# A change to a kernel

A Trainium2 kernel in raw Bass. Each change is traced through the code before it is run; then its result is given, and at the end why.

## The inputs

The reference program's inputs, by name, type and shape:

~~~text
x: float32 [8, 256, 512]
ctx_2048: float32 [8, 256, 512]
g_xattn: float32 [1]
g_ffn: float32 [1]
L0_xattn_Wq: float32 [256, 256]
L0_xattn_bq: float32 [256]
L0_xattn_Wk: float32 [256, 256]
L0_xattn_bk: float32 [256]
L0_xattn_Wv: float32 [256, 256]
L0_xattn_bv: float32 [256]
L0_xattn_Wo: float32 [256, 256]
L0_xattn_bo: float32 [256]
L0_ffn_gate_w: float32 [12, 512]
L0_ffn_w1: float32 [12, 320, 512]
L0_ffn_w2: float32 [12, 512, 320]
L0_ffn_w3: float32 [12, 320, 512]
~~~

## The kernel

This version passes the check below. Parts that the changes do not touch are left out, as marked.

~~~python
from contextlib import ExitStack
import concourse.bass as bass
from concourse import mybir
ALU = mybir.AluOpType
ACT = mybir.ActivationFunctionType
AX_X = mybir.AxisListType.X
F32 = mybir.dt.float32
F16 = mybir.dt.float16
I32 = mybir.dt.int32
U32 = mybir.dt.uint32
U16 = mybir.dt.uint16
P = 128
EPS = 1e-5
class At:
    def __init__(self, i, mul, add):
        self.i, self.mul, self.add = i, mul, add
    def value(self, k=1, c=0):
        if self.i is None:
            return k * self.add + c
        return self.i * (k * self.mul) + (k * self.add + c)
    def before(self, n):
        return At(self.i, self.mul, self.add - n)
def wait(eng, sem, at, k, c=0, alone=None):
    if at.i is None and k * at.add + c <= 0:
        return
    assert k * at.add + c > 0, "a wait against nothing in a loop's first round"
    value = at.value(k, c)
    if alone is not None and at.i is not None:
        value = eng.to_reg(value)
        eng.wait_ge(alone, 1)
    eng.wait_ge(sem, value)
class Signals:
    def __init__(self, sem):
# ... lines 34 to 61 left out
        self.top = sem("top")
        self.turned = sem("turned")
        self.shift = sem("shift")
        self.shst = sem("shst")
        self.shld = sem("shld")
def flamingo_kernel(nc, x, ctx_in, g_xattn, g_ffn, WqT, bq, WkT, bk, WvT, bv, WoT, bo, gateT, wall, out):
    B, C, T = x.shape
    H, DK = 16, C // 16
    CT, TT = C // P, T // P
    NE = gateT.shape[1]
    WCOL = wall.shape[2]
    FT = 3
    F = (WCOL - FT * T) // (2 * TT)
    assert -(-F // P) == FT
    FL = F - (FT - 1) * P
    TOP = 2
    TOK = B * C
    NT = TOK // P
    TILES = (TOP * TOK + NE * (P - 1)) // P
    SCALE = DK ** -0.5
    ZW = H * T // P
    G = H // 2
    SHIFT = 64.0
    PARTS = 3
    GROUPS, GH = H // 4, 4
    RING = 4
    UM = H * TT // 2
    Z_LEAST, Z_MOST = 1e-20, 1e30
    HOT = TOP * NT // 4
    LO = 2048.0
    TR = 4
    LAG = 2
    PIECES = 4
    EB = 4
    HB = 2 * (FT - 1) + 1
    assert 2 * FL == P
    W2 = TT * 2 * F
    WS, HS = 256.0, 16.0
    WQ = WCOL // 4
    q_dram = nc.dram_tensor("q_parts", [2, C, T], F16).ap()
    k_dram = nc.dram_tensor("k_parts", [2, C, T], F16).ap()
    z_dram = nc.dram_tensor("inverse_sums", [GH, GROUPS, T], F32).ap()
    shift_dram = nc.dram_tensor("shift_rows", [H, T], F16).ap()
    xn_dram = nc.dram_tensor("tokens_normed", [TOK, 2 * T], F16).ap()
    w_dram = nc.dram_tensor("weight_parts", [NE, P, 2, WCOL], F16).ap()
    x_v = x.rearrange("b (m p) t -> b p m t", p=P)
    c_v = ctx_in.rearrange("b (m p) t -> b p m t", p=P)
    out_v = out[0:TOK].rearrange("(b m p) t -> b p m t", b=B, p=P)
    top = ExitStack()
    with top:
        def sb(name, shape, dt=F32, stack=top):
            return stack.enter_context(nc.sbuf_tensor(name, shape, dt))
        def sem(name):
            return top.enter_context(nc.semaphore(name))
        res = sb("residual", [P, NT * T])
        ident = sb("ident", [P, P])
        ident16 = sb("ident16", [P, P], F16)
        ones = sb("ones", [P, P])
        below = sb("below", [P, P])
        gate = sb("gate", [P, TT, NE])
        lgT = sb("lgT", [NE, C])
        logits = sb("logits", [P, NT * NE])
        rows = sb("rows", [1, 2 * C + 2])
        cols = sb("cols", [P, 4 * CT + 5])
        ok = sb("ok", [P, ZW])
        ok_min = sb("ok_min", [P, 1])
        bad = sb("bad", [P, 1], U16)
        maxima = sb("maxima", [P, H * TT])
        shift_t = sb("shift_t", [H * TT, P], F16)
# ... lines 131 to 141 left out
        Q = [sb(f"Q{i}", [P, G, T], F16, att) for i in range(2)]
        K = [sb(f"K{i}", [P, G, T], F16, att) for i in range(2)]
        V = [sb(f"V{i}", [P, TT, H, 2 * DK], F32, att) for i in range(2)]
# ... lines 145 to 175 left out
        W = sb("W", [P, EB * 2 * WCOL], F16)
# ... lines 177 to 186 left out
        upto_et = sb("upto_et", [P, NE * NT])
        prev_et = sb("prev_et", [P, NE * NT])
        tot_f = sb("tot_f", [P, NE])
        tot_i = sb("tot_i", [P, NE], I32)
        ntl_i = sb("ntl_i", [P, NE], I32)
        ntl = sb("ntl", [P, NE])
        endt = sb("endt", [P, NE])
        startt = sb("startt", [P, NE])
        slot_e = sb("slot_e", [P, NT, NE])
        slot_m = sb("slot_m", [P, TOP, NT, NE])
        slot_f = sb("slot_f", [P, TOP * NT])
        slot_i = sb("slot_i", [P, TOP * NT], I32)
        til_i = sb("til_i", [P, TOP * NT], I32)
        row_i = sb("row_i", [P, TOP * NT], I32)
        til_f = sb("til_f", [P, TOP * NT])
        row_f = sb("row_f", [P, TOP * NT])
        row_hot = sb("row_hot", [P, TOP * NT, P], F16)
        til_tok = sb("til_tok", [P, TOP * NT, 2, TILES], F16)
        til_w = sb("til_w", [P, TOP * NT, 2, TILES], F16)
        w_hi = sb("w_hi", [P, TOP * NT], F16)
        w_rest = sb("w_rest", [P, TOP * NT])
        w_lo = sb("w_lo", [P, TOP * NT], F16)
        slot_tok = sb("slot_tok", [P, TILES], U32)
        slot_out = sb("slot_out", [P, TILES], U32)
        slot_w = sb("slot_w", [P, TILES])
        slot_pad = sb("slot_pad", [P, TILES])
        spare = sb("spare", [P, 2])
        le = sb("le", [P, TILES, NE])
        et_f = sb("et_f", [P, TILES])
        table = sb("table", [P, TILES + NE], U16)
        xg = [sb(f"xg{i}", [P, 2 * T], F16) for i in range(TR)]
        xT = [sb(f"xT{i}", [P, 2 * TT, P], F16) for i in range(2)]
        act1 = [sb(f"act1_{i}", [P, F]) for i in range(2)]
        hh = [sb(f"hh{i}", [P, F]) for i in range(2)]
        hs = [sb(f"hs{i}", [P, 2 * F], F16) for i in range(2)]
        hT = [sb(f"hT{i}", [P, HB, P], F16) for i in range(2)]
        yo = [sb(f"yo{i}", [P, T]) for i in range(TR)]
        S = [top.enter_context(nc.psum_tensor(f"S{i}", [P, 2 * T], F32)) for i in range(2)]
        O = [top.enter_context(nc.psum_tensor(f"O{i}", [P, T], F32)) for i in range(2)]
        MA = top.enter_context(nc.psum_tensor("MA", [P, T], F32))
        MC = top.enter_context(nc.psum_tensor("MC", [P, T], F32))
        h1_ps, h3_ps = S[0][:, 0:F], S[0][:, T:T + F]
        xt_ps, ht_ps = S[1][:, 0:T].bitcast(F16), S[1][:, T:2 * T].bitcast(F16)
        y_ps = O[0]
        bq_c, bk_c, bo_c = (cols[:, n * CT:(n + 1) * CT] for n in range(3))
        bog_c = cols[:, 3 * CT:4 * CT]
        tg_c = cols[:, 4 * CT:4 * CT + 2]
        tgs_c = cols[:, 4 * CT + 4:4 * CT + 5]
        bv_r = rows[:, 0:C]
        g_r = rows[:, 2 * C:2 * C + 2]
        fast = Signals(lambda name: sem("f_" + name))
        slow = Signals(lambda name: sem("g_" + name))
        s_okall = sem("s_okall")
        s_oksum = sem("s_oksum")
        s_bad = sem("s_bad")
        s_rows = [sem(f"s_rows{i}") for i in range(2)]
        s_done = sem("s_done")
        def both_runs(eng, attention):
            attention(eng, fast, False)
            eng.wait_ge(s_bad, 1)
            with eng.If(eng.value_load(bad[0:1, 0:1], min_val=0, max_val=1) > 0):
                attention(eng, slow, True)
        NCONST2 = 3 + 3 + 1
# ... lines 250 to 263 left out
        A_USES = {n: k for k, n in enumerate(("k0", "k1", "q0", "q1", "v0", "v1"))}
        C_USES = {n: k for k, n in enumerate(("o0", "o1", "t0", "t1", "lg", "lt"))}
        NA, NCU = len(A_USES), len(C_USES)
        EXTRA = {3: "k0", 4: "k1", 5: "q0", 7: "q1", 8: "o0", 9: "v0", 10: "o1", 11: "v1", 12: "t0", 13: "t1",
                 14: "lg", 15: "lt"}
        ON_AT, XN2_AT, SPLIT_AT = 6, 11, 6
        OZ = 16 * 4 * GH
        VS = GROUPS * TT
        def quarters(t):
            if t.i is None and t.add == 0:
                steps, experts = (4, 8, 11, 12), (0,)
            elif t.i is None and t.add == 1:
                steps, experts = (0, 2, 4, 6, 8, 10, 12, 14), (1, 2)
            elif t.i is None and t.add == B:
                steps, experts = (0, 2, 4, 6, 8, 10, 12, 13), (NE - 3, NE - 2)
            elif t.i is None and t.add == B + 1:
                steps, experts = (7, 7), (NE - 1,)
            else:
                steps, experts = (0, 5, 9, 12), (t.before(-1),)
            experts = [e if isinstance(e, At) else At(None, 0, e) for e in experts]
            return [(v, experts[n // 4], n % 4) for n, v in enumerate(steps)]
        def slots(eng, slot):
            slot(eng, At(None, 0, 0), 0, True, False, False)
            slot(eng, At(None, 0, 1), 1, True, True, False)
            with eng.Fori(0, (B - 2) // 2) as i:
                slot(eng, At(i, 2, 2), 0, True, True, True)
                slot(eng, At(i, 2, 3), 1, True, True, True)
            slot(eng, At(None, 0, B), 0, False, True, True)
            slot(eng, At(None, 0, B + 1), 1, False, False, True)
# ... lines 293 to 296 left out
        s_tok = sem("s_tok")
        s_table = sem("s_table")
        s_wr = sem("s_wr")
        s_wf = [sem(f"s_wf{i}") for i in range(2)]
        s_whi, s_wlo = sem("s_whi"), sem("s_wlo")
        s_wst = [sem(f"s_wst{i}") for i in range(2)]
        s_hi = sem("s_hi")
        s_lo = sem("s_lo")
        s_xg = [sem(f"s_xg{i}") for i in range(TR)]
        s_xt = sem("s_xt")
        s_xT = sem("s_xT")
        s_h1 = sem("s_h1")
        s_h = sem("s_h")
        s_silu = sem("s_silu")
        s_hh = sem("s_hh")
        s_ht = sem("s_ht")
        s_hT = sem("s_hT")
        s_y = sem("s_y")
        s_yo = sem("s_yo")
        def tiles(eng, step):
            first = TR - 1
            rounds = (TILES - first - 1) // TR
            for n in range(first):
                step(eng, At(None, 0, n), n)
            with eng.Fori(0, rounds) as i:
                for n in range(first, first + TR):
                    step(eng, At(i, TR, n), n)
            for n in range(first + rounds * TR, TILES):
                step(eng, At(None, 0, n), n)
        def load_expert(eng, e):
            flat = w_dram[e].rearrange("p h n -> p (h n)")
            step = 2 * WCOL // PIECES
            for n in range(PIECES):
                at = (e % EB) * 2 * WCOL + n * step
                eng.dma_start(W[:, at:at + step], flat[:, n * step:(n + 1) * step]).then_inc(s_wr, 16)
        s_add = sem("s_add")
        s_landed = sem("s_landed")
        s_stored = sem("s_stored")
        s_spare = sem("s_spare")
        ranks, hots = [0], []
        block = top.enter_context(nc.Block())
        @block.sync
        def _(sp):
            sp.dma_start(w4[:, 0, :, :], WkT.rearrange("(k p) n -> p k n", p=P)).then_inc(s_const, 16)
            def attention(sp, g, guard):
                sp.sem_inc(g.oz, 16)
                sp.sem_inc(g.xnst, 16)
                def load_batch(b, par):
                    sp.dma_start(ctx_sb[par][:, :, :],
                                 c_v[bass.ds(b.value(), 1)].rearrange("b p m t -> p (b m) t")).then_inc(g.xc, 16)
                    sp.dma_start(res[:, bass.ds(b.value(CT * T), CT * T)].rearrange("p (m t) -> p m t", m=CT),
                                 x_v[bass.ds(b.value(), 1)].rearrange("b p m t -> p (b m) t")).then_inc(g.xc, 16)
                def slot(sp, t, par, a, b_, c):
                    if b_ and guard:
                        bb = t.before(1)
                        wait(sp, g.shld, bb, 32, 0, s_bog)
                        wait(sp, g.shift, bb, 1, 1, s_bog)
                        sp.dma_start(shift_dram.rearrange("h (n p) -> (h n) p", p=P), shift_t[:, :])\
                            .then_inc(g.shst, 16)
                        wait(sp, g.shst, bb, 16, 16, s_bog)
                        for s in range(2):
                            row = 64 * s + PARTS * DK
                            sp.dma_start(Q[1 - par][row:row + 1, :, :],
                                         shift_dram.rearrange("(a g s) t -> s a g t", s=2, a=1)[s]).then_inc(g.shld, 16)
                    if a:
                        wait(sp, g.xc, t, 32, 0, s_bog)
                        wait(sp, g.a_free, t, NA, -NA)
                        load_batch(t, par)
# ... lines 365 to 411 left out
            both_runs(sp, attention)
            sp.sem_inc(s_stored, 1)
            sp.wait_ge(s_pool_c, 5)
            for n in range(TT):
# ... lines 416 to 418 left out
            for e in range(EB // 2, NE):
                if e == EB:
                    sp.wait_ge(s_table, 2)
                if e >= EB:
                    end = sp.value_load(table[0:1, TILES + e - EB:TILES + e - EB + 1], min_val=1,
                                        max_val=TILES + 1)
                    sp.wait_ge(s_y, end)
                if e == NE - 1:
                    for n in range(2):
                        sp.wait_ge(s_wst[n], 16 * 2 * NE)
                sp.wait_ge(s_wr, 16 * PIECES * e)
                load_expert(sp, e)
            sp.wait_ge(s_wr, 16 * PIECES * NE)
        @block.gpsimd
        def _(pool):
# ... lines 434 to 453 left out
                def lo_part(b, parts, f, hi, lo):
                    wait(pool, hi, b, 1, 1)
                    pool.tensor_tensor(parts[:, 1], f[:, :, :], parts[:, 0], ALU.subtract).then_inc(lo, 1)
                def slot(pool, t, par, a, b_, c):
                    if a:
                        pool.wait_ge(s_pool_c, 5)
                        lo_part(t, cs, ctx_sb[par], g.ch, g.cl)
                        wait(pool, g.mv, t, CT, CT, s_pool_c)
                        pool.tensor_scalar(veps[:, :], mv[:, :, 1], EPS, None, ALU.add).then_inc(g.veps, 1)
                        wait(pool, g.veps, t, 1, 1)
                        pool.tensor_tensor(rstd[:, :], veps[:, :], neg_half[:, :], ALU.pow).then_inc(g.rstd, 1)
                        lo_part(t, xs, xn, g.xh, g.xl)
                        lo_part(t, ks, kf, g.kh, g.kl)
                    if c:
                        lo_part(t.before(2), os_, on, g.oh, g.ol)
                    if a:
                        lo_part(t, qs, qf, g.qh, g.ql)
                    if c:
                        bc = t.before(2)
                        wait(pool, g.mv2, bc, CT, CT, s_pool_c)
                        pool.tensor_scalar(veps2[:, :], mv2[:, :, 1], EPS, None, ALU.add).then_inc(g.veps2, 1)
                        wait(pool, g.veps2, bc, 1, 1)
                        pool.tensor_tensor(rstd2[:, :], veps2[:, :], neg_half[:, :], ALU.pow).then_inc(g.rstd2, 1)
                        wait(pool, g.x2h, bc, 1, 1)
                        pool.tensor_tensor(xs2[:, 1], xn2[:, :, :], xs2[:, 0], ALU.subtract).then_inc(g.x2l, 1)
                slots(pool, slot)
            both_runs(pool, attention)
            pool.wait_ge(s_hot, 1)
            for n, values in enumerate((w_hi, w_lo)):
                pool.tensor_tensor(til_w[:, :, n, :], til_tok[:, :, 0, :],
                                   values[:, :].unsqueeze(2).to_broadcast([P, TOP * NT, TILES]), ALU.mult)\
                    .then_inc(s_tilw, 1)
            pool.sem_inc(s_landed, TR)
            pool.wait_ge(s_tok, 1)
            def gather(j):
                if j >= TR:
                    pool.wait_ge(s_xt, j - TR + 1)
                pool.indirect_dma_start(out=xg[j % TR][:, :], out_offset=None, in_=xn_dram[:, :],
                                        in_offset=bass.IndirectOffsetOnAxis(ap=slot_tok[:, j:j + 1], axis=0))\
                    .then_inc(s_xg[j % TR], 16)
            def add(j):
                pool.wait_ge(s_yo, j + 1)
                if j >= 1:
                    pool.wait_ge(s_add, 16 * j)
                    pool.sem_inc(s_landed, 1)
                pool.indirect_dma_start(out=out[:, :],
                                        out_offset=bass.IndirectOffsetOnAxis(ap=slot_out[:, j:j + 1], axis=0),
                                        in_=yo[j % TR][:, :], in_offset=None, compute_op=ALU.add)\
                    .then_inc(s_add, 16)
            for j in range(TR):
                gather(j)
            pool.wait_ge(s_tok, 2)
            pool.wait_ge(s_spare, 16 * TT)
            pool.wait_ge(s_stored, 1)
            for j in range(TILES + LAG):
                if j + TR < TILES:
                    gather(j + TR)
                if j >= LAG:
                    add(j - LAG)
            pool.wait_ge(s_add, 16 * TILES)
        @block.scalar
        def _(act):
            act.dma_start(bv_r, bv.rearrange("(a n) -> a n", a=1)).then_inc(s_rowc, 16)
            for n, g_ in enumerate((g_xattn, g_ffn)):
                act.dma_start(g_r[:, n:n + 1], g_.rearrange("(a n) -> a n", a=1)).then_inc(s_rowc, 16)
            for dst, src in ((bq_c, bq), (bk_c, bk), (bo_c, bo)):
                act.dma_start(dst, src).then_inc(s_const2, 16)
            for n, src in enumerate((WqT, WvT, WoT)):
                act.dma_start(w4[:, n + 1, :, :], src.rearrange("(k p) n -> p k n", p=P)).then_inc(s_const2, 16)
            act.dma_start(gate[:, :, :], gateT.rearrange("(k p) n -> p k n", p=P)).then_inc(s_const2, 16)
            act.wait_ge(s_bias, 2)
            act.activation(tg_c, cols[:, 4 * CT + 2:4 * CT + 4], ACT.Tanh).then_inc(s_tanh, 1)
            def shift_rows(stacks, factor):
                for r0 in (64 * s + 32 for s in range(2)):
                    act.activation(stacks[0][r0:r0 + 32, :, :].rearrange("p g t -> p (g t)"),
                                   ones[r0:r0 + 32, 0:1].to_broadcast([32, G * T]), ACT.Copy, scale=factor)\
                        .then_inc(s_rows[0], 1)
            def load_quarter(e, c):
                act.dma_start(wf[c % 2][:, :], wall[bass.ds(e.value(), 1), :, c * WQ:(c + 1) * WQ]
                              .rearrange("e p n -> p (e n)")).then_inc(s_wf[c % 2], 16)
            def store_quarter(e, c):
                wait(act, s_wlo, e, 4, c + 1, s_bias)
                act.dma_start(w_dram[bass.ds(e.value(), 1), :, :, c * WQ:(c + 1) * WQ]
                              .rearrange("e p h n -> p (e h) n"), wp[c % 2][:, :, :]).then_inc(s_wst[c % 2], 16)
                e, c = (e, c + 2) if c < 2 else (e.before(-1), c - 2)
                if e.i is not None or e.add < NE:
                    load_quarter(e, c)
            def attention(act, g, guard):
                if not guard:
                    act.wait_ge(g.xc, 32)
# ... lines 544 to 547 left out
                def slot(act, t, par, a, b_, c):
                    splits = [] if guard else quarters(t)
                    if not b_:
                        for _, e, c in splits:
# ... lines 552 to 554 left out
                    for u in range(2 * VS):
# ... lines 556 to 558 left out
                        for v, e, c in splits:
                            if u == 2 * min(v + 2, VS - 1) + 1:
                                store_quarter(e, c)
                slots(act, slot)
# ... lines 563 to 567 left out
            for e in range(EB // 2):
                if e >= 1:
                    act.wait_ge(s_wr, 16 * PIECES * e)
                load_expert(act, e)
            act.wait_ge(s_wexp, 1)
            act.activation(el[:, :], dl[:, :], ACT.Exp).then_inc(s_wexp, 1)
            act.activation(warm[:, :], ones[:, 0:1], ACT.Silu)
            def gate_tile(act, j, n):
                wait(act, s_h1, j, 1, 1)
                if n >= 2:
                    wait(act, s_hh, j, 1, -1)
                act.activation(act1[n % 2][:, :], h1_ps, ACT.Silu, scale=1.0 / WS).then_inc(s_silu, 1)
            def hi_part(act, j, n):
                wait(act, s_hh, j, 1, 1)
                if n >= 2:
                    wait(act, s_ht, j, 1, -1)
                act.activation(hs[n % 2][:, 0:F], hh[n % 2][:, :], ACT.Copy).then_inc(s_hi, 1)
            def weigh(act, j, n):
                wait(act, s_y, j, 1, 2)
                wait(act, s_landed, j, 1, 1)
                act.activation(yo[n % TR][:, :], y_ps[:, :], ACT.Copy, scale=slot_w[:, bass.ds(j.value(), 1)])\
                    .then_inc(s_yo, 1)
            def step(act, j, n):
                gate_tile(act, j, n)
                hi_part(act, j, n)
                if n >= 1:
                    weigh(act, j.before(1), n - 1)
                if j.i is None and 1 <= j.add <= 2:
                    store_quarter(At(None, 0, NE - 1), j.add + 1)
# ... lines 597 to 600 left out
        def _(dve):
            def split_projections(ns):
                for n in ns:
                    dve.tensor_scalar(w4s[:, 0, n], w4[:, n], WS, None, ALU.mult).then_inc(s_w4, 1)
                    dve.wait_ge(s_w4, 2 * n + 1)
                    dve.scalar_tensor_tensor(out=w4s[:, 1, n], in0=w4[:, n], scalar=WS, in1=w4s[:, 0, n],
                                             op0=ALU.mult, op1=ALU.subtract).then_inc(s_w4, 1)
            dve.wait_ge(s_const, 16)
            split_projections((0,))
# ... lines 610 to 613 left out
            def done(ins):
                steps[0] += 1
                ins.then_inc(s_r, 1)
                return steps[0]
            def then(n):
                dve.wait_ge(s_r, n)
            def best(sem_best, n0, n1):
                for n in range(n0, n1):
                    dve.max(top8[:, n, :], logits[:, n * NE:(n + 1) * NE]).then_inc(sem_best, 1)
                dve.wait_ge(sem_best, n1 - n0)
                for n in range(n0, n1):
                    dve.max_index(idx8[:, n, :], top8[:, n, :], logits[:, n * NE:(n + 1) * NE]).then_inc(sem_best, 1)
                dve.wait_ge(sem_best, 2 * (n1 - n0))
            def split_quarter(e, c):
                wait(dve, s_wf[c % 2], e, 16 * 2, 16 * (c // 2 + 1), s_tanh)
                wait(dve, s_wst[c % 2], e, 16 * 2, 16 * (c // 2), s_tanh)
                dve.tensor_scalar(wp[c % 2][:, 0], wf[c % 2][:, :], WS, None, ALU.mult).then_inc(s_whi, 1)
                wait(dve, s_whi, e, 4, c + 1)
                dve.scalar_tensor_tensor(out=wp[c % 2][:, 1], in0=wf[c % 2][:, :], scalar=WS,
                                         in1=wp[c % 2][:, 0], op0=ALU.mult, op1=ALU.subtract).then_inc(s_wlo, 1)
            def attention(dve, g, guard):
                dve.sem_inc(g.c_free, 1)
# ... lines 636 to 639 left out
                def rest(b, m, n=1):
                    return res[:, bass.ds(b.value(CT * T, m * T), n * T)]
                def slot(dve, t, par, a, b_, c):
                    bb, bc = t.before(1), t.before(2)
                    if b_ and guard:
                        wait(dve, g.turned, bb, 1)
                        for u in range(UM):
                            wait(dve, g.raw, bb, UM, u + 1)
                            dve.tensor_reduce(maxima[:, 2 * u:2 * u + 2],
                                              S[u % 2][:, :].rearrange("p (n t) -> p n t", n=2), AX_X, ALU.max)\
                                .then_inc(g.top, 1)
                        wait(dve, g.turned, bb, 1, 1)
                        wait(dve, g.shst, bb, 16)
                        dve.tensor_scalar(shift_t[:, :], O[0][0:H * TT, 0:P], -1.0 / SHIFT, None, ALU.mult)\
# ... lines 654 to 662 left out
                    if c:
                        wait(dve, g.zl, bc, 16, 16)
                        if not guard:
                            for n, (bound, op) in enumerate(((Z_LEAST, ALU.is_ge), (Z_MOST, ALU.is_le))):
                                wait(dve, g.ok, bc, 2, 1 + n)
                                dve.scalar_tensor_tensor(out=ok[:, :], in0=zl[:, :], scalar=bound,
                                                         in1=ok[:, :], op0=op, op1=ALU.mult).then_inc(g.ok, 1)
                        dve.reciprocal(zr[:, :], zl[:, :]).then_inc(g.rz, 1)
                        if not (a or b_) and not guard:
                            dve.wait_ge(g.ok, 2 * B + 1)
                            dve.tensor_reduce(ok_min[:, :], ok[:, :], AX_X, ALU.min).then_inc(s_okall, 1)
                            dve.wait_ge(s_oksum, 1)
                            dve.tensor_scalar(bad[:, :], MC[:, 0:1], P - 0.5, None, ALU.is_lt).then_inc(s_bad, 1)
# ... lines 676 to 687 left out
                    for v in range(VS):
# ... lines 689 to 693 left out
                        if t.i is None and t.add == 0 and not guard and v == SPLIT_AT:
                            split_projections((2, 3))
                            dve.wait_ge(s_tanh, 1)
                            dve.tensor_scalar(bog_c, bo_c, tg_c[:, 0:1], None, ALU.mult).then_inc(s_bog, 1)
                            dve.tensor_scalar(tgs_c, tg_c[:, 0:1], 1.0 / WS, None, ALU.mult).then_inc(s_bog, 1)
                            dve.wait_ge(s_bog, 2)
                        if t.i is None and t.add == 0 and not guard and v == 2:
                            dve.wait_ge(s_const2, 16 * NCONST2)
                            split_projections((1,))
                        if a and v == 2:
                            wait(dve, g.rstd, t, 1, 1)
                            wait(dve, g.xl, t, 1)
                            for m in range(CT):
                                dve.tensor_scalar(xn[:, m, :], rest(t, m), mv[:, m, 0:1], rstd[:, m:m + 1],
                                                  ALU.subtract, ALU.mult).then_inc(g.xn, 1)
                            wait(dve, g.xn, t, CT, CT)
                            dve.tensor_copy(xs[:, 0], xn[:, :, :]).then_inc(g.xh, 1)
                        if c and v == ON_AT:
                            wait(dve, g.oz, bc, OZ, OZ + 16)
                            wait(dve, g.ol, bc, 1, 1)
                            if a:
                                wait(dve, g.kl, t, 1, 1)
                            dve.tensor_tensor(on[:, :, :], oc[:, :, :], zc[:, :, :], ALU.mult).then_inc(g.on, 1)
                            wait(dve, g.on, bc, 1, 2)
                            dve.tensor_copy(os_[:, 0], on[:, :, :]).then_inc(g.oh, 1)
# ... lines 719 to 743 left out
                        if c and what in C_USES:
                            wait(dve, g.c_full, bc, NCU, C_USES[what] + 1)
                            if what[0] == "o":
                                m = int(what[1])
                                wait(dve, g.xb, bc, CT, m + 1)
                                dve.scalar_tensor_tensor(out=rest(bc, m), in0=MC[:, :], scalar=tgs_c,
                                                         in1=rest(bc, m), op0=ALU.mult, op1=ALU.add).then_inc(g.c_free, 1)
                            elif what[0] == "t":
                                dve.tensor_copy(xT2[:, int(what[1]), :], MC[:, :]).then_inc(g.c_free, 1)
# ... lines 753 to 764 left out
                        if c and v == XN2_AT:
                            wait(dve, g.rstd2, bc, 1, 1)
                            wait(dve, g.xnst, bc, 16, 16)
                            for m in range(CT):
                                dve.tensor_scalar(xn2[:, m, :], rest(bc, m), mv2[:, m, 0:1], rstd2[:, m:m + 1],
                                                  ALU.subtract, ALU.mult).then_inc(g.xn2, 1)
                            wait(dve, g.xn2, bc, CT, CT)
                            dve.tensor_copy(xs2[:, 0], xn2[:, :, :]).then_inc(g.x2h, 1)
# ... lines 773 to 783 left out
            both_runs(dve, attention)
            dve.sem_inc(s_done, 1)
            dve.wait_ge(s_done, 2)
            best(s_best, NT - CT, NT)
            dve.tensor_tensor(dl[:, :], top8[:, :, 1], top8[:, :, 0], ALU.subtract).then_inc(s_wexp, 1)
            last = done(dve.tensor_copy(idxf[:, :, :], idx8[:, :, 0:TOP].rearrange("p n k -> p k n")))
            then(last)
            dve.wait_ge(s_num, 6)
            e_row = iota_f[:, 0:NE].unsqueeze(1).to_broadcast([P, NT, NE])
            for k in range(TOP):
                last = done(dve.tensor_tensor(onehot[:, k], e_row, idxf[:, k].unsqueeze(2).to_broadcast([P, NT, NE]),
                                              ALU.is_equal))
            then(last)
            ranks[0] = done(dve.tensor_tensor(picks[:, :, :], onehot[:, 0], onehot[:, 1], ALU.add))
            dve.wait_ge(s_wexp, 2)
            last = done(dve.tensor_scalar(el1[:, :], el[:, :], 1.0, None, ALU.add))
            then(last)
            last = done(dve.reciprocal(cw[:, 0], el1[:, :]))
            then(last)
            last = done(dve.tensor_tensor(cw[:, 1], cw[:, 0], el[:, :], ALU.mult))
            then(last)
            last = done(dve.tensor_scalar(cwg[:, :, :], cw[:, :, :], tg_c[:, 1:2], None, ALU.mult))
            then(last)
            last = done(dve.tensor_copy(w_hi[:, :], cwg[:, :, :].rearrange("p k n -> p (k n)")))
            then(last)
            last = done(dve.tensor_tensor(w_rest[:, :], cwg[:, :, :].rearrange("p k n -> p (k n)"), w_hi[:, :],
                                          ALU.subtract))
            then(last)
            last = done(dve.tensor_scalar(w_lo[:, :], w_rest[:, :], LO, None, ALU.mult))
            for n, sign in enumerate((-1.0, 1.0)):
                last = done(dve.tensor_scalar(spare[:, n:n + 1], tok_f[:, 0:1], float(TOK), sign, ALU.add, ALU.mult))
            dve.wait_ge(s_rank, 1)
            last = done(dve.tensor_copy(count_et[:, :].rearrange("p (e n) -> p e n", e=NE),
                                        MC[:, 0:NT * NE].rearrange("p (n e) -> p e n", e=NE)))
            then(last)
            last = done(dve.tensor_tensor_scan(upto_et[:, :], keep_et[:, :], count_et[:, :], 0.0, ALU.mult, ALU.add))
            then(last)
            last = done(dve.tensor_tensor(prev_et[:, :], upto_et[:, :], count_et[:, :], ALU.subtract))
            last = done(dve.tensor_scalar(tot_f[:, :], upto_et[:, NT - 1::NT], float(P - 1), None, ALU.add))
            then(last)
            last = done(dve.tensor_copy(tot_i[:, :], tot_f[:, :]))
            then(last)
            last = done(dve.tensor_scalar(ntl_i[:, :], tot_i[:, :], 7, None, ALU.logical_shift_right))
            then(last)
            last = done(dve.tensor_copy(ntl[:, :], ntl_i[:, :]))
            then(last)
            last = done(dve.tensor_tensor_scan(endt[:, :], ones[:, 0:NE], ntl[:, :], 0.0, ALU.mult, ALU.add))
            then(last)
            last = done(dve.tensor_tensor(startt[:, :], endt[:, :], ntl[:, :], ALU.subtract))
            then(last)
            last = done(dve.scalar_tensor_tensor(
                out=prev_et[:, :].rearrange("p (e n) -> p e n", e=NE),
                in0=startt[:, :].unsqueeze(2).to_broadcast([P, NE, NT]), scalar=float(P),
                in1=prev_et[:, :].rearrange("p (e n) -> p e n", e=NE), op0=ALU.mult, op1=ALU.add))
            then(last)
            last = done(dve.tensor_tensor(slot_e[:, :, :], MA[:, 0:NT * NE].rearrange("p (n e) -> p n e", e=NE),
                                          prev_et[:, :].rearrange("p (e n) -> p n e", e=NE), ALU.add))
            then(last)
            for k in range(TOP):
                last = done(dve.tensor_tensor(slot_m[:, k], onehot[:, k], slot_e[:, :, :], ALU.mult))
            then(last)
            last = done(dve.tensor_reduce(slot_f[:, :], slot_m[:, :, :, :].rearrange("p k n e -> p (k n) e"), AX_X,
                                          ALU.add))
            then(last)
            last = done(dve.tensor_copy(slot_i[:, :], slot_f[:, :]))
            then(last)
            last = done(dve.tensor_scalar(til_i[:, :], slot_i[:, :], 7, None, ALU.logical_shift_right))
            last = done(dve.tensor_scalar(row_i[:, :], slot_i[:, :], P - 1, None, ALU.bitwise_and))
            then(last)
            last = done(dve.tensor_copy(til_f[:, :], til_i[:, :]))
            last = done(dve.tensor_copy(row_f[:, :], row_i[:, :]))
            then(last)
            PAIRS = TOP * NT
            last = done(dve.tensor_tensor(til_tok[:, :, 0, :], iota_f[:, 0:TILES].unsqueeze(1).to_broadcast([P, PAIRS, TILES]),
                                          til_f[:, :].unsqueeze(2).to_broadcast([P, PAIRS, TILES]), ALU.is_equal))
            then(last)
            dve.sem_inc(s_hot, 1)
            last = done(dve.tensor_tensor(til_tok[:, :, 1, :], til_tok[:, :, 0, :],
                                          tok_f[:, :].unsqueeze(2).to_broadcast([P, PAIRS, TILES]), ALU.mult))
            for n in range(0, PAIRS, HOT):
                hots.append(done(dve.tensor_tensor(
                    row_hot[:, n:n + HOT, :], iota_f[:, :].unsqueeze(1).to_broadcast([P, HOT, P]),
                    row_f[:, n:n + HOT].unsqueeze(2).to_broadcast([P, HOT, P]), ALU.is_equal)))
            dve.wait_ge(s_tab, 1)
            tab = MC[:, 0:2 * TILES].rearrange("p (k n) -> p k n", k=2)
            dve.tensor_copy(slot_tok[:, :], tab[:, 1]).then_inc(s_tok, 1)
            last = done(dve.tensor_scalar(slot_pad[:, :], tab[:, 0], spare[:, 0:1], spare[:, 1:2], ALU.mult, ALU.add))
            then(last)
            dve.tensor_tensor(slot_out[:, :], tab[:, 1], slot_pad[:, :], ALU.add).then_inc(s_tok, 1)
            last = done(dve.tensor_tensor(le[:, :, :], endt[:, :].unsqueeze(1).to_broadcast([P, TILES, NE]),
                                          iota_f[:, 0:TILES].unsqueeze(2).to_broadcast([P, TILES, NE]), ALU.is_le))
            then(last)
            last = done(dve.tensor_reduce(et_f[:, :], le[:, :, :], AX_X, ALU.add))
            then(last)
            last = done(dve.tensor_scalar(et_f[:, :], et_f[:, :], float(NE - 1), None, ALU.min))
            then(last)
            dve.tensor_scalar(table[:, TILES:TILES + NE], endt[:, :], 1.0, None, ALU.add).then_inc(s_table, 1)
            dve.tensor_scalar(table[:, 0:TILES], et_f[:, :], 1.0, 16.0 * PIECES, ALU.add, ALU.mult).then_inc(s_table, 1)
            dve.wait_ge(s_tab, 2)
            last = done(dve.tensor_scalar(slot_w[:, :], MA[:, TILES:2 * TILES], 1.0 / (LO * WS * HS), None, ALU.mult))
            then(last)
            dve.scalar_tensor_tensor(out=slot_w[:, :], in0=MA[:, 0:TILES], scalar=1.0 / (WS * HS), in1=slot_w[:, :],
                                     op0=ALU.mult, op1=ALU.add).then_inc(s_tok, 1)
            def x_out(dve, j, n):
                wait(dve, s_xt, j, 1, 1)
                if n >= 2:
                    wait(dve, s_h, j, 1, -1)
                dve.tensor_copy(xT[n % 2][:, :, :], xt_ps.rearrange("p (k n) -> p k n", n=P)).then_inc(s_xT, 1)
            def step(dve, j, n):
                par = n % 2
                wait(dve, s_silu, j, 1, 1)
                if n >= 1:
                    wait(dve, s_ht, j, 1, -1)
                wait(dve, s_h, j, 1, 1)
                dve.scalar_tensor_tensor(out=hh[par][:, :], in0=h3_ps, scalar=HS / WS, in1=act1[par][:, :],
                                         op0=ALU.mult, op1=ALU.mult).then_inc(s_hh, 1)
                if n < TILES - 1:
                    x_out(dve, At(j.i, j.mul, j.add + 1), n + 1)
                wait(dve, s_hi, j, 1, 1)
                dve.tensor_tensor(hs[par][:, F:F + FL], hh[par][:, F - FL:F], hs[par][:, F - FL:F], ALU.subtract)
                dve.tensor_tensor(hs[par][:, F + FL:2 * F], hh[par][:, 0:F - FL], hs[par][:, 0:F - FL], ALU.subtract)\
                    .then_inc(s_lo, 1)
                wait(dve, s_ht, j, 1, 1)
                if n >= 2:
                    wait(dve, s_y, j, 1)
                dve.tensor_copy(hT[par][:, :, :], ht_ps[:, 0:HB * P].rearrange("p (k n) -> p k n", n=P))\
                    .then_inc(s_hT, 1)
                if j.i is None and j.add < 2:
                    split_quarter(At(None, 0, NE - 1), j.add + 2)
            x_out(dve, At(None, 0, 0), 0)
            tiles(dve, step)
        @block.tensor
        def _(pe):
            pe.wait_ge(s_rowc, 16 * 3)
# ... lines 918 to 921 left out
            def attention(pe, g, guard):
# ... lines 923 to 935 left out
                def row_maxima(b, par):
# ... lines 937 to 949 left out
                    wait(pe, g.os, b, GROUPS, 0, s_bias)
                    pe.transpose(O[0][0:H * TT, 0:P], maxima[:, :], ident[:, :]).then_inc(g.turned, 1)
                    wait(pe, g.shld, b, 32, 32)
                def values(b, par, v):
# ... lines 954 to 966 left out
                PASSES = ((0, 0), (1, 0), (0, 1))
                def project(t, par, what):
# ... lines 969 to 972 left out
                    if what[0] == "v":
                        for i in range(2):
                            st = 2 * m + i
                            for n, (wp_, xp) in enumerate(PASSES):
                                for k in range(CT):
                                    last = pe.matmul(MA[:, i * C:(i + 1) * C], cs[:, xp, k, st * P:(st + 1) * P],
                                                     w4s[:, wp_, 2, k, :], start=(n == 0 and k == 0),
                                                     stop=(n == len(PASSES) - 1 and k == CT - 1))
                    else:
                        w, src, hi, lo = (1, xs, g.xh, g.xl) if what[0] == "q" else (0, cs, g.ch, g.cl)
                        last = three(MA, w, m, src, t, hi, lo, m == 0, 1)
                    last.then_inc(g.a_full, 1)
                def three(bank, w, m, src, b, hi, lo, first, c):
                    for n, (wp_, xp) in enumerate(PASSES):
                        if first and n == 0:
                            if w == 3 and b.i is not None:
                                pe.wait_ge(s_w4, 8)
                            wait(pe, hi, b, 1, 1)
                        if first and xp == 1:
                            wait(pe, lo, b, 1, c)
                        for k in range(CT):
                            last = pe.matmul(bank[:, :], w4s[:, wp_, w, k, m * P:(m + 1) * P], src[:, xp, k, :],
                                             start=(n == 0 and k == 0), stop=(n == len(PASSES) - 1 and k == CT - 1))
                    return last
                def output(b, what):
                    wait(pe, g.c_free, b, NCU, C_USES[what] + 1, s_bias if what == "lt" else None)
                    if what[0] == "o":
                        m = int(what[1])
# ... lines 1001 to 1058 left out
            last.then_inc(s_tab, 1)
            pe.wait_ge(s_table, 2)
            pe.sem_inc(s_y, 1)
            def turn_x(j, n):
                pe.wait_ge(s_xg[n % TR], At(j.i, j.mul // TR, j.add // TR).value(16, 16))
                wait(pe, s_xT, j, 1)
                for k in range(2 * TT):
                    last = pe.transpose(xt_ps[:, k * P:(k + 1) * P], xg[n % TR][:, k * P:(k + 1) * P], ident16[:, :])
                last.then_inc(s_xt, 1)
            def weights_of(j):
                one = 16 * PIECES
                landed = pe.value_load(table[0:1, bass.ds(j.value(), 1)], min_val=one, max_val=one * NE)
                return landed, ((landed - one) & (one * (EB - 1))) * (2 * WCOL // one)
            def hidden(j, par, off):
                for n, (ps, full) in enumerate(((h1_ps, s_h1), (h3_ps, s_h))):
                    for k in range(TT):
                        for xp, w in ((0, 0), (0, 1), (1, 0)):
                            last = pe.matmul(ps, xT[par][:, xp * TT + k, :],
                                             W[:, bass.ds(off + (w * WCOL + (2 * k + n) * F), F)],
                                             start=(k == 0 and (xp, w) == (0, 0)),
                                             stop=(k == TT - 1 and (xp, w) == (1, 0)))
                    last.then_inc(full, 1)
            def turn_h(j, par):
                wait(pe, s_lo, j, 1, 1)
                wait(pe, s_hT, j, 1)
                for k in range(HB):
                    c = (F + FL if k % 2 else 0) + k // 2 * P if k < HB - 1 else F - FL
                    last = pe.transpose(ht_ps[:, k * P:(k + 1) * P], hs[par][:, c:c + P], ident16[:, :])
                last.then_inc(s_ht, 1)
            def down(j, par, off):
                wait(pe, s_hT, j, 1, 1)
                wait(pe, s_yo, j, 1)
                products = [(2 * k + hp, P, k, w) for k in range(FT - 1) for hp, w in ((0, 0), (0, 1), (1, 0))]
                products += [(HB - 1, FL, FT - 1, 1), (HB - 1, P, FT - 1, 0)]
                for n, (block, rows_, k, w) in enumerate(products):
                    last = pe.matmul(y_ps[:, :], hT[par][0:rows_, block, :],
                                     W[0:rows_, bass.ds(off + (w * WCOL + W2 + k * T), T)],
                                     start=(n == 0), stop=(n == len(products) - 1))
                last.then_inc(s_y, 1)
# ... lines 1098 to 1114 left out
def kernel(**inputs):
# ... lines 1116 to 1120 left out
    NE, F, T = w1.shape
    FT = -(-F // P)
# ... lines 1123 to 1139 left out
    args = [nc.dram_tensor(k, v.shape, mybir.dt.from_np(v.dtype), kind="ExternalInput").ap()
            for k, v in arrays.items()]
    B, C, T = a["x"].shape
    out = nc.dram_tensor("out", [B * C + P, T], F32, kind="ExternalOutput").ap()
# ... lines 1144 to 1147 left out
~~~

## The check

Each version is built for the chip and then run in the instruction-level simulator with its race detector on. The run must end, and the outputs must be finite and agree with the reference within bounds. A version can fail by a data race, a semaphore race, a deadlock, NaN or inf, wrong values, a read of memory that it has not written, or a refusal by the build. The simulator fills memory that was never written with NaN and refuses most reads of bytes that still belong to an earlier tile.

## Change 1, to the kernel above

~~~diff
--- before.py
+++ after.py
@@ -331,6 +331,7 @@
                 eng.dma_start(W[:, at:at + step], flat[:, n * step:(n + 1) * step]).then_inc(s_wr, 16)
         s_add = sem("s_add")
         s_landed = sem("s_landed")
+        s_addb = [sem(f"s_addb{i}") for i in range(TR)]
         s_stored = sem("s_stored")
         s_spare = sem("s_spare")
         ranks, hots = [0], []
@@ -483,7 +484,7 @@
                 pool.tensor_tensor(til_w[:, :, n, :], til_tok[:, :, 0, :],
                                    values[:, :].unsqueeze(2).to_broadcast([P, TOP * NT, TILES]), ALU.mult)\
                     .then_inc(s_tilw, 1)
-            pool.sem_inc(s_landed, TR)
+            pool.sem_inc(s_landed, TR-2)
             pool.wait_ge(s_tok, 1)
             def gather(j):
                 if j >= TR:
@@ -493,13 +494,13 @@
                     .then_inc(s_xg[j % TR], 16)
             def add(j):
                 pool.wait_ge(s_yo, j + 1)
-                if j >= 1:
-                    pool.wait_ge(s_add, 16 * j)
+                if j >= 3:
+                    pool.wait_ge(s_addb[(j - 3) % TR], 16 * ((j - 3) // TR + 1))
                     pool.sem_inc(s_landed, 1)
                 pool.indirect_dma_start(out=out[:, :],
                                         out_offset=bass.IndirectOffsetOnAxis(ap=slot_out[:, j:j + 1], axis=0),
                                         in_=yo[j % TR][:, :], in_offset=None, compute_op=ALU.add)\
-                    .then_inc(s_add, 16)
+                    .then_inc(s_addb[j % TR], 16)
             for j in range(TR):
                 gather(j)
             pool.wait_ge(s_tok, 2)
@@ -510,7 +511,8 @@
                     gather(j + TR)
                 if j >= LAG:
                     add(j - LAG)
-            pool.wait_ge(s_add, 16 * TILES)
+            for n in range(TR):
+                pool.wait_ge(s_addb[n], 16 * len(range(n, TILES, TR)))
         @block.scalar
         def _(act):
             act.dma_start(bv_r, bv.rearrange("(a n) -> a n", a=1)).then_inc(s_rowc, 16)
~~~

### Trace

1. Hunks in order.
 - A new list `s_addb` of TR=4 semaphores.
 - The seed of `s_landed` goes from `TR` (4) to `TR-2` (2).
 - In `add(j)` the wait changes from `s_add >= 16*j` for j>=1 to `s_addb[(j-3)%4] >= 16*((j-3)//4+1)` for j>=3, and the `s_landed` increment moves under that same condition. The scatter's increment moves to `s_addb[j%TR]`.
 - The closing wait on `s_add` becomes four waits on `s_addb`.
 - Buffers concerned: `yo[0..3]` in SBUF and `out` in DRAM.

2. New names. `s_addb` is made in the same scope as `s_add`, before the blocks run. `s_add` stays allocated, and no printed line waits on it any more. Four more semaphores are needed. The full count is not visible because `Signals` is partly left out; the Trainium skill's overview gives 256 per core, and nothing printed comes near that.

3. Do the per-slot values make a semaphore race? `s_addb[0]` is incremented by adds 0, 4, 8. Add 4 is issued after add(3) on the Pool queue, and add(3) waited `s_addb[0] >= 16`. So two increments of one slot are never in flight together, and each wait has a single source. Closing waits: slot n receives `len(range(n, TILES, 4))` adds, 16 each, which matches. Closed by the `j >= 3` wait.

4. Who consumes `s_landed`? ScalarE, in `weigh`: `wait(act, s_landed, j, 1, 1)`, so weigh(j) needs `s_landed >= j+1`, then writes `yo[n % TR]` and increments `s_yo`.
 In the kernel before the change, add(j) makes the value 4+j once add(j-1) has landed. weigh(4) needs 5, given by add(1) after add 0 landed: exactly the slot reuse rule for four buffers.

5. The same run with the new lines.
 - After the seed, `s_landed` = 2.
 - weigh(0) needs 1 and passes; `s_yo`=1.
 - weigh(1) needs 2 and passes; `s_yo`=2.
 - weigh(2) needs 3. The value is 2.
 - Pool: add(0) needs `s_yo >= 1` and issues without an `s_landed` increment (j<3). add(1) needs `s_yo >= 2` and does likewise. add(2) begins with `pool.wait_ge(s_yo, j + 1)`, that is 3, which only weigh(2) can give.

6. Could another increment lift `s_landed` to 3? Printed increments are the seed `pool.sem_inc(s_landed, TR-2)` and the one inside `if j >= 3`. The latter sits behind `pool.wait_ge(s_yo, 4)` of add(3), which needs weigh(3), and weigh(3) follows weigh(2) in ScalarE's program. The old counts in step 4 balance without any hidden increment. Lines 597 to 600 are left out, but nothing there is needed for the old balance. So ScalarE waits on Pool and Pool waits on ScalarE, in every schedule.

7. Would the count have worked with another view of j? In general add(j) leaves `2 + (j-2) = j`, so weigh(j) needs the increment of add(j+1), which needs weigh(j+1). The circle is in the arithmetic, independent of timing. TILES exceeds 3, since `tiles` runs three steps before its loop, so weigh(2) exists.

8. Does the gather side break it? gather(j+4) waits `s_xt >= j+1`, fed by TensorE. Pool reaches j=4 of its loop, issues gather(8) if there is one, then stops in add(2). TensorE then stops in turn, since `down` waits `wait(pe, s_yo, j, 1)`. No escape there.

9. A second suspicion: do adds now overlap on `out`? add(1) no longer waits for add(0), and both are accumulating scatters into `out[:, :]`. The Trainium skill on DMA says an accumulate reads its destination and writes later with nothing holding the bytes, even from the same ring, so an earlier semaphore must be waited for. Each token has TOP=2 slots in different experts' tiles, and padded slots go to rows at TOK and above, so tiles can share rows. Adds 0 and 1 are unordered at completion. Whether these two name a common row depends on the routing: tiles 0 and 1 hold one expert's distinct tokens if that expert fills more than one tile. If the detector takes the whole of `out`, it may report this before the stall.

10. Weighing. The stall at weigh(2) is certain on every schedule. The unordered accumulates are a real fault whose report on adds 0 and 1 depends on rows or on how the detector bounds the scatter. The forecast is a hang with ScalarE at `s_landed >= 3` and Pool at `s_yo >= 3`, a data race being the next likeliest report.

Verdict before the run: it deadlocks (chance of passing: 2 in 100).

### Result

The version deadlocked.

~~~text
DeadlockException: Deadlock detected!
simulate(): machine quiescent with 5 timeline(s) still parked — deadlock:
  Core 0: PL waits for ACT, ACT waits for PL.
  The program has branches, so an instruction said to be still to come may never run.
  Core 0: PL is stuck at I-1189 (RegisterMove, just before kernel.py:500): s_yo (Sem246) is 2 and must be >= 3. ACT I-3030 (Activation, kernel.py:590) would add 1, but comes 1 instruction after I-10836, where ACT is stuck; 8 more instructions would add to it.
  Core 0: ACT is stuck at I-10836 (FusedRegOps, just before kernel.py:590): s_landed (Sem248) is 2 and must be >= 3. PL I-1197 (EventSemaphore, just before kernel.py:500) would add 1, but comes 4 instructions after I-1189, where PL is stuck; 39 more instructions would add to it.
  Core 0: DVE is stuck at I-5083 (EventSemaphore, just before kernel.py:900): s_silu (Sem241) is 4 and must be >= 5. ACT I-3018 (Activation, kernel.py:581) adds 1 on each pass of its loop, and ACT is stuck in that loop at I-10836; 7 more instructions would add to it.
  Core 0: SP is stuck at I-776 (EventSemaphore, just before kernel.py:331): s_y (Sem245) is 4 and must be >= 8. PE I-9186 (Matmult, kernel.py:1096) adds 1 on each pass of its loop, and PE is stuck in that loop at I-9357; 8 more instructions would add to it.
  Core 0: PE is stuck at I-9357 (RegisterAlu, just before kernel.py:1096): s_yo (Sem246) is 2 and must be >= 3. ACT I-3030 (Activation, kernel.py:590) would add 1, but comes 1 instruction after I-10836, where ACT is stuck; 8 more instructions would add to it.
~~~

## Why change 1 failed

Another version passed the same check. Against the failing version (the hunks that bear on the fault; 4 others are left out):

~~~diff
--- before.py
+++ after.py
@@ -484,7 +489,7 @@
                 pool.tensor_tensor(til_w[:, :, n, :], til_tok[:, :, 0, :],
                                    values[:, :].unsqueeze(2).to_broadcast([P, TOP * NT, TILES]), ALU.mult)\
                     .then_inc(s_tilw, 1)
-            pool.sem_inc(s_landed, TR-2)
+            pool.sem_inc(s_landed, TR)
             pool.wait_ge(s_tok, 1)
             def gather(j):
                 if j >= TR:
@@ -493,26 +498,38 @@
                                         in_offset=bass.IndirectOffsetOnAxis(ap=slot_tok[:, j:j + 1], axis=0))\
                     .then_inc(s_xg[j % TR], 16)
             def add(j):
-                pool.wait_ge(s_yo, j + 1)
-                if j >= 3:
-                    pool.wait_ge(s_addb[(j - 3) % TR], 16 * ((j - 3) // TR + 1))
+                if j >= DEEP:
+                    pool.wait_ge(s_add[(j - DEEP) % TR], 16 * ((j - DEEP) // TR + 1))
                     pool.sem_inc(s_landed, 1)
+                if 1 <= j < TR + DEEP - 1:
+                    pool.wait_ge(s_yo, j + 1)
+                    pool.wait_ge(s_add[(j - 1) % TR], 16 * ((j - 1) // TR + 1))
+                elif j >= 1:
+                    turn = pool.value_load(turns[0:1, j:j + 1], min_val=0, max_val=3)
+                    behind1 = pool.to_reg((turn & 1) * 16 + 16 * ((j - 1) // TR))
+                    behind2 = pool.to_reg((turn & 2) * 8 + 16 * ((j - 2) // TR))
+                    pool.wait_ge(s_yo, j + 1)
+                    pool.wait_ge(s_add[(j - 1) % TR], behind1)
+                    pool.wait_ge(s_add[(j - 2) % TR], behind2)
+                else:
+                    pool.wait_ge(s_yo, 1)
                 pool.indirect_dma_start(out=out[:, :],
                                         out_offset=bass.IndirectOffsetOnAxis(ap=slot_out[:, j:j + 1], axis=0),
                                         in_=yo[j % TR][:, :], in_offset=None, compute_op=ALU.add)\
-                    .then_inc(s_addb[j % TR], 16)
+                    .then_inc(s_add[j % TR], 16)
             for j in range(TR):
                 gather(j)
             pool.wait_ge(s_tok, 2)
             pool.wait_ge(s_spare, 16 * TT)
             pool.wait_ge(s_stored, 1)
+            pool.wait_ge(s_turns, 1)
             for j in range(TILES + LAG):
                 if j + TR < TILES:
                     gather(j + TR)
                 if j >= LAG:
                     add(j - LAG)
             for n in range(TR):
-                pool.wait_ge(s_addb[n], 16 * len(range(n, TILES, TR)))
+                pool.wait_ge(s_add[n], 16 * len(range(n, TILES, TR)))
         @block.scalar
         def _(act):
             act.dma_start(bv_r, bv.rearrange("(a n) -> a n", a=1)).then_inc(s_rowc, 16)
~~~

`pool.sem_inc(s_landed, TR-2)` seeds `s_landed` with 2, and `add` raises it only under `if j >= 3`, after `pool.wait_ge(s_yo, j + 1)`. `weigh(j)` does `wait(act, s_landed, j, 1, 1)`, so it needs j+1. `weigh(0)` and `weigh(1)` pass and leave `s_yo` at 2. `weigh(2)` needs `s_landed` 3, first given in `add(3)`, behind `add(2)`, which needs `s_yo` 3, which only `weigh(2)` gives. The message shows exactly this pair: PL at I-1189 with `s_yo` 2 of 3, ACT at I-10836 with `s_landed` 2 of 3. DVE, SP and PE stop in consequence.

In the kernel before the change the seed was 4 and `add(j)` left 4+j. The repair returns the seed to `TR`, which breaks the circle. `DEEP` is not printed; if it is 3, as in the failing version's `j >= 3`, `add(j)` now leaves j+2, and `weigh(4)` takes its 5 from `add(3)` once add 0 has landed. That cures it. The repair also moves the increment ahead of the `s_yo` wait; the seed alone already opens the cycle.

The code's semaphore arithmetic decides the case. A chip would hang as well: the waits cannot be met on any schedule, which the Trainium skill's page on debugging hangs names as a usual cause (not run).

The trace in hindsight. Step 5 decided it, and step 7 gave the general arithmetic; both agree with the message.

Step 2 is false where it says "nothing printed comes near that" of 256: the message numbers `s_landed` Sem248, and by declaration order `s_addb`, `s_stored` and `s_spare` likely end at 254.

The result settles step 9's doubt about order: the stall was reported, not a race. That adds 0 and 1 could overlap was real in the code. The passing version lacks this fault: for j from 1 up to `TR + DEEP - 2` it waits for add j-1 (5 if `DEEP` is 3), and later the value loaded from `turns`, whose making is not printed, decides whether it waits for adds j-1 and j-2.

Step 6 left lines 597 to 600 open, harmlessly.

To carry over. When a change lowers a semaphore's seed or delays its first increment, recompute which producer step meets each consumer's count, and whether that step itself waits on the same consumer.
